# A change to a kernel

A Trainium2 kernel in Tile for eight cores. Each change is traced through the code before it is run; then its result is given, and at the end why.

## The inputs

From the reference program:

~~~python
kernel_name = 'mk_flamingo_gated_d1_seqx_r2_3d3e7c'
~~~

The reference program's inputs, by name, type and shape, before any split over the cores:

~~~text
x: bfloat16 [8, 224, 1024]
ctx_2048: bfloat16 [8, 750, 1024]
g_xattn: bfloat16 [1]
g_ffn: bfloat16 [1]
L0_xattn_Wq: bfloat16 [1024, 1024]
L0_xattn_Wk: bfloat16 [1024, 1024]
L0_xattn_Wv: bfloat16 [1024, 1024]
L0_ffn_w1: bfloat16 [2816, 1024]
L0_ffn_w2: bfloat16 [2816, 1024]
L0_ffn_w3: bfloat16 [1024, 2816]
~~~

## The kernel

This version passes the check below.

~~~python
import math
from concourse import bass, mybir
from concourse.libnrt import PhysicalAddress, get_dma_mask_from_physical
from concourse.masks import make_identity
from concourse.replica_groups import logical_to_physical_core_id
F32 = mybir.dt.float32
BF = mybir.dt.bfloat16
ALU = mybir.AluOpType
ACT = mybir.ActivationFunctionType
AX = mybir.AxisListType
ET = mybir.EngineType
GROUPS = [list(range(8))]
CORES = ("core_a", "core_b", "hbm")
def input_shard_spec():
    return {
        "x": (CORES, None, None),
        "ctx_2048": (CORES, None, None),
        "L0_xattn_Wq": (None, CORES),
        "L0_xattn_Wk": (None, CORES),
        "L0_xattn_Wv": (None, CORES),
        "L0_ffn_w1": (None, CORES),
        "L0_ffn_w2": (None, CORES),
        "L0_ffn_w3": (CORES, None),
    }
D = 1024
T = 224
M = 750
H = 32
NT = 22
QT = (0, 96)
NEARLY = 3
TG = (37.5, 41.5, 43.7)
def kernel(tc, ins, outs):
    nc = tc.nc
    with tc.manual_schedule(engines={ET.PE, ET.Activation, ET.DVE, ET.SP, ET.Pool}):
        _body(tc, nc, ins, outs[0])
def _body(tc, nc, ins, out):
    x, ctx = ins["x"], ins["ctx_2048"]
    wg = [nc.dram_tensor(f"wg{i}", [8, 128, NT * 128], BF) for i in range(3)]
    def hold(inst, on):
        tc.add_manual_dep(
            inst.ins, on.ins.name,
            mybir.DependencyInfo(mybir.DependencyClass.Sync, mybir.DependencyReason.DATA), reason="order",
        )
    def copy(eng, o, i):
        if eng is nc.scalar:
            return nc.scalar.copy(out=o, in_=i)
        return eng.tensor_copy(out=o, in_=i)
    from contextlib import ExitStack
    es = ExitStack()
    with es:
        keep = es.enter_context(tc.sbuf_pool(name="keep", bufs=1))
        ident = keep.tile([128, 128], BF, name="ident")
        xt = keep.tile([128, 2, D], BF, name="xt")
        x1 = keep.tile([128, 2, D], F32, name="x1")
        xnT = keep.tile([128, 8, T], BF, name="xnT")
        gates = keep.tile([128, 2], F32, name="gates")
        sums = keep.tile([128, 2, H], F32, name="sums")
        st1 = keep.tile([128, 2, 2, 6], F32, name="st1")
        st2 = keep.tile([128, 2, 8, 6], F32, name="st2")
        blk = keep.tile([128, 128], BF, name="blk")
        cst = keep.tile([128, 3], F32, name="cst")
        ones_c = keep.tile([128, 128], F32, name="ones_c")
        th = keep.tile([128, 3, 2], F32, name="th")
        wc_early = [[keep.tile([128, 8, 256], BF, name=f"we{c}_{i}") for i in range(2)] for c in range(NEARLY)]
        ps_ctx = tc.psum_pool(name="ps", bufs=1)
        ps = ps_ctx.__enter__()
        att_ctx = tc.sbuf_pool(name="att", bufs=1)
        att = att_ctx.__enter__()
        ctxT = att.tile([128, 8, 768], BF, name="ctxT")
        wKa = att.tile([128, 8, 512], BF, name="wKa")
        wKb = att.tile([128, 8, 512], BF, name="wKb")
        wQ = att.tile([128, 8, D], BF, name="wQ")
        wV = att.tile([128, 8, D], BF, name="wV")
        kT = att.tile([128, 8, 768], BF, name="kT")
        qT = att.tile([128, 8, T], BF, name="qT")
        vA = att.tile([128, 6, H, 33], BF, name="vA")
        wraw = [att.tile([128, 8, 128], BF, name=f"wraw{i}") for i in range(3)]
        wTa = att.tile([128, 512], BF, name="wTa")
        wTb = att.tile([128, 512], BF, name="wTb")
        wTq = att.tile([128, D], BF, name="wTq")
        wTv = att.tile([128, D], BF, name="wTv")
        fr = [att.tile([128, NT, 128], BF, name=f"fr{i}") for i in range(3)]
        wT = fr
        g2 = att.tile([128, 2], BF, name="g2")
        ld_ctx = tc.sbuf_pool(name="ld", bufs=1)
        ld = ld_ctx.__enter__()
        cn = ld.tile([128, 6, D], BF, name="cn")
        wkv = ins["L0_xattn_Wk"][:, :].rearrange("(t p) d -> p t d", p=128)
        c3 = ctx[0, 0:640, :].rearrange("(t p) d -> p t d", p=128)
        nc.sync.dma_start(out=wraw[0][:, 0:4, :], in_=wkv[:, 0:4, :])
        nc.sync.dma_start(out=cn[:, 0:2, :], in_=c3[:, 0:2, :])
        nc.sync.dma_start(out=cn[:, 2:4, :], in_=c3[:, 2:4, :])
        nc.sync.dma_start(out=cn[:, 4, :], in_=c3[:, 4, :])
        nc.sync.dma_start(out=cn[0:110, 5, :], in_=ctx[0, 640:750, :])
        nc.sync.dma_start(out=wraw[0][:, 4:8, :], in_=wkv[:, 4:8, :])
        make_identity(nc, ident[:])
        nc.scalar.preload_act_table_set("natural_log_exp_and_others")
        nc.vector.memset(blk[:], 0.0)
        for i in range(4):
            nc.vector.memset(blk[32 * i : 32 * i + 32, 32 * i : 32 * i + 32], 1.0 / 32)
        for i, v in enumerate((1e-5, 1e-6, 0.0)):
            nc.vector.memset(cst[:, i : i + 1], v)
        nc.vector.memset(ones_c[:], 1.0)
        nc.vector.memset(ctxT[:, :, M:768], 0.0)
        nc.vector.memset(kT[:, :, M:768], 0.0)
        nc.vector.memset(vA[:, :, :, 32:33], 1.0)
        def transposes(src_list, kp=128):
            p = ps.tile([128, 8, 128], BF, name="tp", tag="pj", bufs=3)
            for j, s in enumerate(src_list):
                nc.tensor.transpose(p[:, j, 0:kp], s, ident[0:kp, 0:kp])
            return p
        def kv_evac(eng, dst, p, n):
            return copy(
                eng, dst.rearrange("p (s c) -> p s c", s=2), p[:, 0:n, :].rearrange("p t (c s) -> p s (t c)", s=2)
            )
        p = transposes([wraw[0][:, j, :] for j in range(4)])
        ev_a = kv_evac(nc.vector, wTa[:], p, 4)
        def tctx(t, eng):
            kp = 128 if t < 5 else 110
            p = transposes([cn[0:kp, t, 128 * j : 128 * j + 128] for j in range(8)], kp)
            copy(eng, ctxT[:, :, 128 * t : 128 * t + kp], p[:, :, 0:kp])
        for t in range(5):
            tctx(t, nc.scalar if t % 2 == 0 else nc.vector)
        p = transposes([wraw[0][:, 4 + j, :] for j in range(4)])
        ev_b = kv_evac(nc.vector, wTb[:], p, 4)
        tctx(5, nc.scalar)
        h = nc.sync.dma_start(out=wraw[1][:], in_=ins["L0_xattn_Wq"][:, :].rearrange("(t p) d -> p t d", p=128))
        hold(h, ev_a)
        nc.sync.dma_start(out=wraw[2][:], in_=ins["L0_xattn_Wv"][:, :].rearrange("(t p) d -> p t d", p=128))
        nc.sync.dma_start(out=xt[:, 0, :], in_=x[0, 0:128, :])
        nc.sync.dma_start(out=xt[:, 1, :], in_=x[0, 96:224, :])
        nc.sync.dma_start(out=g2[:, 0:1], in_=ins["g_xattn"][None, :].to_broadcast([128, 1]))
        nc.sync.dma_start(out=g2[:, 1:2], in_=ins["g_ffn"][None, :].to_broadcast([128, 1]))
        cc_ctx = tc.collective(replica_groups=GROUPS, shared_outs=[wKa[:], wKb[:], wQ[:]], sems=3)
        cc = cc_ctx.__enter__()
        def bcast(i, dst, src):
            inc = cc.remote_dma_broadcast_einops(dst[:], src[:], remote_sem=cc.sems[i], repeat="R p f -> S p R f")
            cc.wait_inc(cc.sems[i], inc, acquire=[dst[:]])
        bcast(0, wKa, wTa)
        bcast(1, wKb, wTb)
        for i, nm in enumerate(["L0_ffn_w1", "L0_ffn_w2"]):
            h = nc.sync.dma_start(out=fr[i][:], in_=ins[nm][:, :].rearrange("(t p) d -> p t d", p=128))
            if i == 0:
                hold(h, cc.triggers[1])
        nc.sync.dma_start(out=fr[2][:], in_=ins["L0_ffn_w3"][:, :].rearrange("p (t h) -> p t h", h=128))
        ld_ctx.__exit__(None, None, None)
        wk_ctx = tc.sbuf_pool(name="wk", bufs=1, reuse_waits="tile")
        wk = wk_ctx.__enter__()
        ops = []
        bufs = dict(pj=3, raw=3, sq=3, rr=2, qa=2, s=2, P=3, av=1)
        def op(eng, cost, fn, deps=(), prio=5.0, ready=0.0, alloc=(), free=()):
            o = dict(e=eng, c=cost, fn=fn, deps=list(deps), p=prio, r=ready, alloc=alloc, free=list(free), t=None, i=len(ops))
            ops.append(o)
            return o
        def pj(name):
            return ps.tile([128, 512], F32, name=name, tag="pj", bufs=3)
        def kv_of(g):
            if g < 4:
                return (wKa if g < 2 else wKb), 128 * (g % 2), 256
            return wV, 128 * (g - 4), 512
        def norm_ops(mm, h, dst, n, prio):
            def ev():
                h["raw"] = wk.tile([128, 375], BF, name="raw", tag="raw", bufs=3)
                nc.vector.tensor_copy(out=h["raw"][:, 0:n], in_=h["p"][:, 0:n])
                h["sq"] = wk.tile([128, 375], BF, name="sq", tag="sq", bufs=3)
                nc.vector.tensor_tensor(out=h["sq"][:, 0:n], in0=h["raw"][:, 0:n], in1=h["raw"][:, 0:n], op=ALU.mult)
            def bk():
                h["p2"] = pj("p2")
                nc.tensor.matmul(h["p2"][:, 0:n], lhsT=blk[:], rhs=h["sq"][:, 0:n], start=True, stop=True)
            def ln():
                h["r"] = wk.tile([128, 375], F32, name="rr", tag="rr", bufs=2)
                nc.scalar.activation(out=h["r"][:, 0:n], in_=h["p2"][:, 0:n], func=ACT.Ln, bias=cst[:, 1:2])
                nc.scalar.activation(out=h["r"][:, 0:n], in_=h["r"][:, 0:n], func=ACT.Exp, scale=-0.5)
            def mu():
                nc.vector.tensor_tensor(out=dst, in0=h["raw"][:, 0:n], in1=h["r"][:, 0:n], op=ALU.mult)
            f = n / 375.0
            o1 = op("D", 0.25 + 0.6 * f, ev, [mm], 1.0, alloc=("raw", "sq"), free=[("pj", mm)])
            o2 = op("P", 0.02 + 0.18 * f, bk, [o1], 0.0, alloc=("pj",), free=[("sq", o1)])
            o3 = op("A", 0.4 + 0.55 * f, ln, [o2], 0.5, alloc=("rr",), free=[("pj", o2)])
            return op("D", 0.1 + 0.38 * f, mu, [o3], 0.8, free=[("raw", o1), ("rr", o3)])
        def K(g, hf, prio, ready):
            h = {}
            c0 = 375 * hf
            def mm():
                w, o, _ = kv_of(g)
                h["p"] = pj("pp")
                for dt in range(8):
                    nc.tensor.matmul(
                        h["p"][:, 0:375], lhsT=w[:, dt, o : o + 128], rhs=ctxT[:, dt, c0 : c0 + 375],
                        start=dt == 0, stop=dt == 7,
                    )
            m = op("P", 1.57, mm, ready_deps.get(("w", g // 2), []), prio, ready, alloc=("pj",))
            return norm_ops(m, h, kT[:, g, c0 : c0 + 375], 375, prio)
        def Q(g, prio, deps):
            h = {}
            def mm():
                h["p"] = pj("pq")
                for dt in range(8):
                    nc.tensor.matmul(
                        h["p"][:, 0:T], lhsT=wQ[:, dt, 128 * g : 128 * g + 128], rhs=xnT[:, dt, :],
                        start=dt == 0, stop=dt == 7,
                    )
            m = op("P", 0.95, mm, deps, prio, T_WQ, alloc=("pj",))
            return norm_ops(m, h, qT[:, g, :], T, prio)
        def V(j, kt, prio, ready):
            h = {}
            def mm():
                w, _, s_ = kv_of(2 * j)
                o = s_ + 256 * (j - 2 if j >= 2 else 0)
                h["p"] = pj("pv")
                for dt in range(8):
                    nc.tensor.matmul(
                        h["p"][:, 0:256], lhsT=ctxT[:, dt, 128 * kt : 128 * kt + 128], rhs=w[:, dt, o : o + 256],
                        start=dt == 0, stop=dt == 7,
                    )
            def ev():
                nc.vector.tensor_copy(
                    out=vA[:, kt, 8 * j : 8 * j + 8, 0:32],
                    in_=h["p"][:, 0:256].rearrange("p (h c) -> p h c", c=32),
                )
            m = op("P", 1.09, mm, ready_deps.get(("w", j), []), prio, ready, alloc=("pj",))
            return op("D", 0.36, ev, [m], 1.0, free=[("pj", m)])
        Ps = {}
        s_all = ps.tile([128, 4, 2, 256], F32, name="s_all")
        def S(g, kt, deps):
            sv = s_all[:, :, kt % 2, 0:T]
            def mm():
                if kt == 0:
                    Ps[g] = wk.tile([128, 4, 6, T], BF, name="P", tag="P", bufs=3)
                for i in range(4):
                    nc.tensor.matmul(
                        sv[:, i, :],
                        lhsT=kT[32 * i : 32 * i + 32, g, 128 * kt : 128 * kt + 128],
                        rhs=qT[32 * i : 32 * i + 32, g, :],
                        start=True, stop=True, tile_position=(32 * i, 0),
                    )
            def ex():
                nc.scalar.activation(out=Ps[g][:, :, kt, :], in_=sv, func=ACT.Exp, scale=32.0**-0.5)
            m = op("P", 0.23, mm, deps, 1.0 + 0.01 * g, alloc=("s", "P") if kt == 0 else ("s",))
            return m, op("A", 0.82, ex, [m], 1.0, free=[("s", m)])
        def AV(g, p0, deps):
            h = {}
            def mm():
                P = Ps[g]
                o = h["o"] = ps.tile([128, 2, 4, 64], F32, name="o", tag="av", bufs=1)
                for q in range(2):
                    for i in range(4):
                        for kt in range(6):
                            kp = 128 if kt < 5 else 110
                            nc.tensor.matmul(
                                o[:, q, i, 0:33],
                                lhsT=P[0:kp, i, kt, QT[q] : QT[q] + 128],
                                rhs=vA[0:kp, kt, 4 * g + i, :],
                                start=kt == 0, stop=kt == 5,
                            )
            def epi():
                o = h["o"]
                sm = sums[:, :, 4 * g : 4 * g + 4]
                nc.vector.tensor_copy(out=sm, in_=o[:, :, :, 32])
                rg = wk.tile([128, 2, 4], F32, name="rg", tag="rg", bufs=2)
                nc.vector.reciprocal(out=rg[:], in_=sm)
                nc.vector.tensor_scalar(out=rg[:], in0=rg[:], scalar1=gates[:, 0:1], scalar2=None, op0=ALU.mult)
                tmp = wk.tile([128, 2, 4, 32], F32, name="tmp", tag="tmp", bufs=1)
                nc.vector.tensor_tensor(
                    out=tmp[:], in0=o[:, :, :, 0:32], in1=rg[:].unsqueeze(3).to_broadcast([128, 2, 4, 32]), op=ALU.mult
                )
                nc.vector.tensor_tensor(
                    out=x1[:, :, 128 * g : 128 * g + 128],
                    in0=tmp[:].rearrange("p q i c -> p q (i c)"),
                    in1=xt[:, :, 128 * g : 128 * g + 128], op=ALU.add,
                )
                for q in range(2):
                    nc.vector.bn_stats(out=st2[:, q, g, :], in_=x1[:, q, 128 * g : 128 * g + 128])
            m = op("P", 1.38, mm, deps, 2.0, alloc=("av",), free=[("P", p0)])
            op("D", 2.05, epi, [m], 3.0, free=[("av", m)])
            return m
        def ln_stats(src, stats, pool):
            mv = pool.tile([128, 2, 2], F32, name="mv", tag="mv", bufs=1)
            rs = pool.tile([128, 2], F32, name="rs", tag="rs", bufs=1)
            xn = pool.tile([128, 2, D], BF, name="xn", tag="xn", bufs=1)
            for q in range(2):
                nc.vector.bn_aggr(out=mv[:, q, :], in_=stats[:, q, :, :].rearrange("p a b -> p (a b)"))
            nc.scalar.activation(out=rs[:], in_=mv[:, :, 1], func=ACT.Ln, bias=cst[:, 0:1])
            nc.scalar.activation(out=rs[:], in_=rs[:], func=ACT.Exp, scale=-0.5)
            for q in range(2):
                nc.vector.tensor_scalar(
                    out=xn[:, q, :], in0=src[:, q, :], scalar1=mv[:, q, 0:1], scalar2=rs[:, q : q + 1],
                    op0=ALU.subtract, op1=ALU.mult,
                )
            return xn
        def ln_T(xn, q):
            o0, c0 = ((0, 0), (32, 128))[q]
            p = transposes([xn[:, q, 128 * j : 128 * j + 128] for j in range(8)])
            copy((nc.vector, nc.scalar)[q], xnT[:, :, c0 : c0 + 128 - o0], p[:, :, o0:128])
        ready_deps = {}
        T_WKB, T_WQ, T_FR, T_WV = 27.2, 33.2, (37.2, 41.2, 43.4), 49.8
        def tr_ops(srcs, evac, eng, ecost, prio, deps=(), ready=0.0, eprio=1.2):
            h = {}
            def mm():
                h["p"] = transposes(srcs())
            n = op("P", 0.08 + 0.067 * evac[1], mm, deps, prio, ready, alloc=("pj",))
            return op(eng, ecost, lambda: evac[0](h["p"]), [n], eprio, free=[("pj", n)])
        def tq_ev(p):
            copy(nc.scalar, wTq[:], p[:].rearrange("p t o -> p (t o)"))
            bcast(2, wQ, wTq)
            cc_ctx.__exit__(None, None, None)
        o_tq = tr_ops(lambda: [wraw[1][:, j, :] for j in range(8)], (tq_ev, 8), "A", 0.95, 0.1, ready=21.2, eprio=0.1)
        def tv_ev(p):
            kv_evac(nc.vector, wTv[:], p, 8)
            with tc.collective(replica_groups=GROUPS, shared_outs=[wV[:]], sems=1) as c1:
                inc = c1.remote_dma_broadcast_einops(wV[:], wTv[:], remote_sem=c1.sems[0], repeat="R p f -> S p R f")
                c1.wait_inc(c1.sems[0], inc, acquire=[wV[:]])
        o_tv = tr_ops(
            lambda: [wraw[2][:, j, :] for j in range(8)], (tv_ev, 8), "D", 1.2, 3.0, deps=[o_tq], ready=30.0, eprio=1.2
        )
        def ln1s(q):
            for c in range(2):
                nc.vector.bn_stats(out=st1[:, q, c, :], in_=xt[:, q, 512 * c : 512 * c + 512])
        ls = [op("D", 1.25, lambda q=q: ln1s(q), (), 1.5, 23.4 + 0.8 * q) for q in range(2)]
        lnh = {}
        def l1():
            lnh["mv"] = wk.tile([128, 2, 2], F32, name="mv1", tag="mv", bufs=1)
            for q in range(2):
                nc.vector.bn_aggr(out=lnh["mv"][:, q, :], in_=st1[:, q, :, :].rearrange("p a b -> p (a b)"))
        def l2():
            lnh["rs"] = wk.tile([128, 2], F32, name="rs1", tag="rs", bufs=1)
            lnh["ge"] = att.tile([128, 2], F32, name="ge")
            nc.scalar.activation(out=lnh["rs"][:], in_=lnh["mv"][:, :, 1], func=ACT.Ln, bias=cst[:, 0:1])
            nc.scalar.activation(out=lnh["rs"][:], in_=lnh["rs"][:], func=ACT.Exp, scale=-0.5)
            nc.scalar.activation(out=lnh["ge"][:], in_=g2[:], func=ACT.Exp, scale=2.0)
        def l3(q):
            if q == 0:
                lnh["xn"] = wk.tile([128, 2, D], BF, name="xn1", tag="xn", bufs=1)
            nc.vector.tensor_scalar(
                out=lnh["xn"][:, q, :], in0=xt[:, q, :], scalar1=lnh["mv"][:, q, 0:1], scalar2=lnh["rs"][:, q : q + 1],
                op0=ALU.subtract, op1=ALU.mult,
            )
        def l4():
            ge = lnh["ge"]
            nc.vector.tensor_scalar(out=ge[:], in0=ge[:], scalar1=1.0, scalar2=None, op0=ALU.add)
            nc.vector.reciprocal(out=ge[:], in_=ge[:])
            nc.vector.tensor_scalar(out=gates[:], in0=ge[:], scalar1=-2.0, scalar2=1.0, op0=ALU.mult, op1=ALU.add)
        o1 = op("D", 0.3, l1, ls, 0.5)
        o2 = op("A", 0.55, l2, [o1], 0.2)
        o3 = op("D", 0.65, lambda: l3(0), [o2], 0.5)
        o4 = op("D", 0.65, lambda: l3(1), [o3], 0.5)
        op("D", 0.4, l4, [o2], 2.0)
        xtr = []
        for q in range(2):
            o0, c0 = ((0, 0), (32, 128))[q]
            def xe(p, q=q, o0=o0, c0=c0):
                copy((nc.vector, nc.scalar)[q], xnT[:, :, c0 : c0 + 128 - o0], p[:, :, o0:128])
            xtr.append(
                tr_ops(
                    lambda q=q: [lnh["xn"][:, q, 128 * j : 128 * j + 128] for j in range(8)], (xe, 8),
                    "DA"[q], (0.65, 0.75)[q], 0.5, deps=[(o3, o4)[q]], eprio=0.6,
                )
            )
        part = att.tile([128, 8], F32, name="part")
        nc.vector.memset(part[:, 6:8], 0.0)
        def gsum(i, c):
            if c == 1:
                nc.vector.tensor_reduce(
                    out=part[:, 2 * i + c : 2 * i + c + 1], in_=fr[i][:, 11 * c : 11 * c + 11, :], axis=AX.XY,
                    op=ALU.add, apply_absolute_value=True,
                )
                return
            junk = wk.tile([128, 11, 128], BF, name="junk", tag="qa", bufs=2)
            nc.scalar.activation(
                out=junk[:], in_=fr[i][:, 11 * c : 11 * c + 11, :], func=ACT.Abs,
                accum_out=part[:, 2 * i + c : 2 * i + c + 1],
            )
        o_gs = []
        for i in range(3):
            for c in range(2):
                o = op("AD"[c], (1.4, 1.6)[c], lambda i=i, c=c: gsum(i, c), (), 0.3, T_FR[i], alloc=(("qa",), ())[c])
                if c == 0:
                    o["free"].append(("qa", o))
                o_gs.append(o)
        gh = {}
        def gp1():
            gh["pg"] = pj("pg")
            nc.tensor.matmul(gh["pg"][0:1, 0:8], lhsT=ones_c[:, 0:1], rhs=part[:], start=True, stop=True)
        def gp2():
            gp = keep.tile([1, 8], F32, name="gp")
            nc.vector.tensor_copy(out=gp[:], in_=gh["pg"][0:1, 0:8])
            gh["gall"] = gall = keep.tile([1, 8, 8], F32, name="gall")
            with tc.collective(replica_groups=GROUPS, shared_outs=[gall[:]], sems=1, stream="g") as c2:
                inc = c2.remote_dma_broadcast_einops(gall[:], gp[:], remote_sem=c2.sems[0], repeat="R p f -> S p R f")
                c2.wait_inc(c2.sems[0], inc, acquire=[gall[:]])
        def gp3():
            gs = gh["gs"] = keep.tile([1, 4], F32, name="gs")
            nc.vector.tensor_reduce(
                out=gs[:], in_=gh["gall"][:].rearrange("p r (f c) -> p f r c", c=2), axis=AX.XY, op=ALU.add
            )
        def gp4():
            gh["pg2"] = pj("pg2")
            nc.tensor.matmul(gh["pg2"][:, 0:4], lhsT=ones_c[0:1, :], rhs=gh["gs"][:], start=True, stop=True)
        def gp5():
            gsb = keep.tile([128, 3], F32, name="gsb")
            nc.vector.tensor_scalar(
                out=gsb[:], in0=gh["pg2"][:, 0:3], scalar1=1.0 / (2816 * 1024), scalar2=1e-8, op0=ALU.mult, op1=ALU.add
            )
            for s, v in ((0, 0.5), (1, -0.5)):
                nc.vector.tensor_scalar(out=th[:, :, s], in0=gsb[:], scalar1=v, scalar2=None, op0=ALU.mult)
        a1 = op("P", 0.1, gp1, o_gs, 0.0, alloc=("pj",))
        a2 = op("D", 0.15, gp2, [a1], 0.0, free=[("pj", a1)])
        a3 = op("X", 5.5, lambda: None, [a2])
        a4 = op("D", 0.2, gp3, [a3], 0.0)
        a5 = op("P", 0.1, gp4, [a4], 0.0, alloc=("pj",))
        o_th = op("D", 0.5, gp5, [a5], 0.0, free=[("pj", a5)])
        o_fT = {}
        for i in range(3):
            for t0 in (0, 8, 16):
                n = min(8, NT - t0)
                def fe(p, i=i, t0=t0, n=n):
                    copy(nc.vector, wT[i][:, t0 : t0 + n, :], p[:, 0:n, :])
                o_fT[i, t0] = tr_ops(
                    lambda i=i, t0=t0, n=n: [fr[i][:, t0 + k, :] for k in range(n)], (fe, n), "D", 0.6, 4.0 + i,
                    deps=o_gs[2 * i : 2 * i + 2], eprio=1.4,
                )
        fcc = {}
        qh = {}
        def qsend(i):
            if not fcc:
                fcc["ctx"] = tc.collective(replica_groups=GROUPS, shared_outs=[w[:] for w in wg], sems=3, stream="g")
                fcc["cc"] = fcc["ctx"].__enter__()
            c3_ = fcc["cc"]
            inc = c3_.remote_dma_broadcast_einops(
                wg[i][:, :, :], wT[i][:].rearrange("p t f -> p (t f)"), remote_sem=c3_.sems[i], repeat="R p f -> S R p f"
            )
            c3_.wait_inc(c3_.sems[i], inc, acquire=[wg[i][:, :, :]])
            if i == 2:
                fcc["ctx"].__exit__(None, None, None)
            if i == 1:
                for cq in range(NEARLY):
                    load_w12(wc_early[cq], cq)
        def quant(i, c, step):
            v = wT[i][:, 11 * c : 11 * c + 11, :]
            if step == 0:
                qh[i, c] = wk.tile([128, 11, 128], BF, name="qa", tag="qa", bufs=2)
                nc.vector.tensor_scalar(out=qh[i, c][:], in0=v, scalar1=th[:, i, 1:2], scalar2=None, op0=ALU.is_lt)
            elif step == 1:
                nc.vector.tensor_scalar(out=v, in0=v, scalar1=th[:, i, 0:1], scalar2=None, op0=ALU.is_gt)
            else:
                nc.vector.tensor_tensor(out=v, in0=v, in1=qh[i, c][:], op=ALU.subtract)
                if c == 1:
                    qsend(i)
        pq_ = None
        for i in range(3):
            for c in range(2):
                dps = [o_th] + [o_fT[i, t0] for t0 in (0, 8, 16)] + ([pq_] if pq_ else [])
                b1 = op("D", 0.56, lambda i=i, c=c: quant(i, c, 0), dps, 2.5, alloc=("qa",))
                b2 = op("D", 0.56, lambda i=i, c=c: quant(i, c, 1), [b1], 2.5)
                pq_ = op("D", 0.86, lambda i=i, c=c: quant(i, c, 2), [b2], 2.5, free=[("qa", b1)])
        def load_w12(tiles, c):
            for i in range(2):
                nc.sync.dma_start(
                    out=tiles[i][:], in_=wg[i][:, :, 256 * c : 256 * c + 256].rearrange("r p f -> p r f")
                )
        xv = op("X", 0.0, lambda: None, [o_tv], ready=T_WV)
        ready_deps[("w", 2)] = ready_deps[("w", 3)] = [xv]
        heavy = "K0 V0 K1 Q0 Q1 K2 Q2 K3 Q3 V1 K4 Q4 K5 Q5 V2 K6 Q6 K7 Q7 V3".split()
        kq, vv = {}, {}
        for n, u in enumerate(heavy):
            g = int(u[1])
            pr = 10.0 + n
            if u[0] == "K":
                for hf in range(2):
                    kq["K", g, hf] = K(g, hf, pr, 19.0 if g < 2 else T_WKB if g < 4 else 0.0)
            elif u[0] == "Q":
                kq["Q", g] = Q(g, pr, xtr)
            else:
                for kt in range(6):
                    vv[g, kt] = V(g, kt, pr, 19.0 if g == 0 else T_WKB if g == 1 else 0.0)
        prev = []
        for g in range(8):
            exs = []
            for kt in range(6):
                need = [kq["Q", g]] + [kq["K", g, hf] for hf in range(2) if kt == 2 or (kt < 2) == (hf == 0)]
                m, e = S(g, kt, need + prev)
                prev = [m]
                exs.append(e)
                if kt == 0:
                    p0 = m
            AV(g, p0, exs + [vv[g // 2, kt] for kt in range(6)])
        free_at = dict(P=19.1, D=18.3, A=19.1, X=0.0)
        rel = {k: [] for k in bufs}
        slot = {}
        todo = list(ops)
        order = []
        LAT = 0.22
        while todo:
            best = None
            per = {}
            for o in todo:
                if any(d["t"] is None for d in o["deps"]):
                    continue
                st = max(free_at[o["e"]] if o["e"] != "X" else 0.0, o["r"])
                for d in o["deps"]:
                    st = max(st, d["t"] + d["c"] + (LAT if d["e"] != o["e"] else 0.06))
                ok = True
                for rg_ in o["alloc"]:
                    k = len(rel[rg_]) - bufs[rg_]
                    if k >= 0:
                        if rel[rg_][k] is None:
                            ok = False
                            break
                        st = max(st, rel[rg_][k] + LAT)
                if ok:
                    per.setdefault(o["e"], []).append((st, o))
            assert per, [o["i"] for o in todo]
            for e, lst in per.items():
                m0 = min(z[0] for z in lst)
                st, o = min((z for z in lst if z[0] <= m0 + 0.05), key=lambda z: (z[1]["p"], z[1]["i"]))
                if best is None or st < best[0]:
                    best = (st, o)
            st, o = best
            o["t"] = st
            todo.remove(o)
            order.append(o)
            if o["e"] != "X":
                free_at[o["e"]] = st + o["c"]
            for rg_ in o["alloc"]:
                slot[rg_, o["i"]] = len(rel[rg_])
                rel[rg_].append(None)
            for rg_, src_ in o["free"]:
                rel[rg_][slot[rg_, src_["i"]]] = st + o["c"]
        for o in order:
            o["fn"]()
        xn2 = ln_stats(x1, st2, wk)
        ln_T(xn2, 0)
        ln_T(xn2, 1)
        wk_ctx.__exit__(None, None, None)
        att_ctx.__exit__(None, None, None)
        ps_ctx.__exit__(None, None, None)
        fp = es.enter_context(tc.sbuf_pool(name="ffn", bufs=1, reuse_waits="tile"))
        ps2 = es.enter_context(tc.psum_pool(name="ps2", bufs=1, reuse_waits="tile"))
        hT = fp.tile([128, NT, T], BF, name="hT")
        w3 = fp.tile([128, 8, NT, 128], BF, name="w3")
        wts = dict(enumerate(wc_early))
        for c in range(NEARLY, 11):
            wts[c] = [fp.tile([128, 8, 256], BF, name=f"wc{i}", tag=f"wc{i}", bufs=4) for i in range(2)]
            load_w12(wts[c], c)
        for dc in range(2):
            for c in range(11):
                nc.sync.dma_start(
                    out=w3[:, 4 * dc : 4 * dc + 4, 2 * c : 2 * c + 2, :].rearrange("p r t d -> p r (t d)"),
                    in_=wg[2][4 * dc : 4 * dc + 4, :, 256 * c : 256 * c + 256].rearrange("r p f -> p r f"),
                )
        def up(t):
            w = wts[t // 2]
            o = 128 * (t % 2)
            u = ps2.tile([128, 2, T], F32, name="u", tag="u", bufs=4)
            for i in range(2):
                for dt in range(8):
                    nc.tensor.matmul(
                        u[:, i, :], lhsT=w[i][:, dt, o : o + 128], rhs=xnT[:, dt, :], start=dt == 0, stop=dt == 7
                    )
            sg = fp.tile([128, T], F32, name="sg", tag="sg", bufs=3)
            nc.scalar.activation(out=sg[:], in_=u[:, 0, :], func=ACT.Sigmoid)
            nc.vector.tensor_tensor(out=hT[:, t, :], in0=sg[:], in1=u[:, 1, :], op=ALU.mult)
        for t in range(NT):
            up(t)
        pieces = ((0, 0, 512), (1, 0, 512), (0, 512, 256), (0, 768, 256), (1, 512, 256), (1, 768, 256))
        gat = [nc.dram_tensor(f"gat{i}", [8, 112, n], BF) for i, (q, _, n) in enumerate(pieces)]
        with tc.collective(
            replica_groups=GROUPS, shared_outs=[g[:, :, :] for g in gat], sems=len(pieces), stream="o"
        ) as cc:
            for i, (q, c0, n) in enumerate(pieces):
                y = ps2.tile([128, 512], F32, name="y", tag="y", bufs=4)
                for t in range(NT):
                    nc.tensor.matmul(
                        y[:, 0:n], lhsT=hT[:, t, QT[q] : QT[q] + 128],
                        rhs=w3[:, c0 // 128 : (c0 + n) // 128, t, :],
                        start=t == 0, stop=t == NT - 1,
                    )
                obc = fp.tile([128, n], BF, name="obc", tag=f"obc{i}")
                nc.vector.scalar_tensor_tensor(
                    out=obc[:], in0=y[:, 0:n], scalar=gates[:, 1:2], in1=x1[:, q, c0 : c0 + n], op0=ALU.mult, op1=ALU.add,
                )
                r0, o0, rows = 16 * q, 112 * q, 112
                for arm in tc.SwitchCoreId([ET.Pool, ET.SP], n=128):
                    rank = arm.logical % 8
                    phys = [logical_to_physical_core_id(arm.logical - rank + r, arm.node_id_4) for r in range(8)]
                    masks = [get_dma_mask_from_physical(phys[r], phys[0]) for r in range(8)]
                    if rank == 0:
                        if i == 0:
                            cc.wait_entry_barrier(synchronizes=[])
                        cc.wait_inc(
                            cc.sems[i], sum(bin(m).count("1") for m in masks[1:]), acquire=[gat[i][:, :, :]]
                        )
                        nc.sync.dma_start(out=out[0, o0 : o0 + rows, c0 : c0 + n], in_=obc[r0 : r0 + rows, :])
                        nc.sync.dma_start(out=out[1:8, o0 : o0 + rows, c0 : c0 + n], in_=gat[i][1:8, :, :])
                    else:
                        pa = PhysicalAddress.from_phys(phys[0], node_id=arm.node_id_4)
                        cc.remote_dma(
                            gat[i][rank, :, :], obc[r0 : r0 + rows, :], remote_sem=cc.sems[i],
                            pid=pa.pnc, routing_id=pa.rid, dma_engine_mask=masks[rank],
                        )
~~~

## The check

Each version is built for the chip and then run in the instruction-level simulator with its race detector on. The run must end, and the outputs must be finite and agree with the reference within bounds. A version can fail by a data race, a semaphore race, a deadlock, NaN or inf, wrong values, a read of memory that it has not written, or a refusal by the build. The simulator fills memory that was never written with NaN and refuses most reads of bytes that still belong to an earlier tile. Tile gives a tile its slot at its first write; tiles of one tag take their slots in the order in which the code first writes them, while other ready work may be reordered; a deadlock over slots is found when the kernel is built. The race detector takes semaphore waits and drains, with what follows from them, as order. Queue order serves between TensorE's matmuls and transposes, except in the row-tile case below; on another engine it does not order a compute instruction's write after an earlier compute instruction's read, whatever the distance. It also counts as data races, when nothing orders them, two engines on one PSUM bank and 32-partition quadrant, reads included; two matmuls from different row tiles of one tiling mode into one bank and quadrant; and two Pool instructions in which different Q7 cores both read or both write the same 16 partitions, the cores being counted from each operand's start partition. A wait on an engine's compute instruction covers its earlier compute instructions. Most reads of SBUF or PSUM bytes last written under another tensor's name are refused, padding included.

## Change 1, to the kernel above

~~~diff
--- before.py
+++ after.py
@@ -223,20 +223,27 @@
             return op("D", 0.36, ev, [m], 1.0, free=[("pj", m)])
         Ps = {}
         s_all = ps.tile([128, 4, 2, 256], F32, name="s_all")
+        s_mm, s_ex = ([], []), ([], [])
         def S(g, kt, deps):
             sv = s_all[:, :, kt % 2, 0:T]
             def mm():
                 if kt == 0:
                     Ps[g] = wk.tile([128, 4, 6, T], BF, name="P", tag="P", bufs=3)
                 for i in range(4):
-                    nc.tensor.matmul(
+                    ins_ = nc.tensor.matmul(
                         sv[:, i, :],
                         lhsT=kT[32 * i : 32 * i + 32, g, 128 * kt : 128 * kt + 128],
                         rhs=qT[32 * i : 32 * i + 32, g, :],
                         start=True, stop=True, tile_position=(32 * i, 0),
                     )
+                    for e_ in s_ex[1 - kt % 2][-3:]:
+                        tc.declare_no_dep(ins_.ins, e_.ins, reason="other half of the bank")
+                    s_mm[kt % 2].append(ins_)
             def ex():
-                nc.scalar.activation(out=Ps[g][:, :, kt, :], in_=sv, func=ACT.Exp, scale=32.0**-0.5)
+                ins_ = nc.scalar.activation(out=Ps[g][:, :, kt, :], in_=sv, func=ACT.Exp, scale=32.0**-0.5)
+                for e_ in s_mm[1 - kt % 2][-12:]:
+                    tc.declare_no_dep(ins_.ins, e_.ins, reason="other half of the bank")
+                s_ex[kt % 2].append(ins_)
             m = op("P", 0.23, mm, deps, 1.0 + 0.01 * g, alloc=("s", "P") if kt == 0 else ("s",))
             return m, op("A", 0.82, ex, [m], 1.0, free=[("s", m)])
         def AV(g, p0, deps):
~~~

### Trace

1. The diff touches S(g, kt) only. It adds the lists s_mm and s_ex, one pair per half.
   - In mm, each matmul handle is kept, and `declare_no_dep` is called against the last 3 exps of the other half.
   - In ex, the activation handle is kept, and `declare_no_dep` is called against the last 12 matmuls of the other half.
   - Memory touched: `s_all`, in PSUM. No tag, shape, semaphore or index of an access changes.

2. Where do the two halves lie? `s_all = ps.tile([128, 4, 2, 256], F32)` is 4 x 2 x 256 x 4 = 8192 bytes per partition, which is four 2 KiB banks. One index i is 2 x 256 x 4 = 2048 bytes, exactly one bank. The parity index `kt % 2` moves 1024 bytes inside that bank. So bank i holds bytes 0..895 for even kt (T = 224, 224 x 4 = 896) and 1024..1919 for odd kt.

3. Who uses those banks? The matmul for i writes `sv[:, i, :]`, with lhsT of 128 columns, so all 128 partitions and all four quadrants of bank i are written. The activation reads `in_=sv`, which is all four banks on all 128 partitions. Hence every S matmul and every S exp share a bank and quadrant, whatever the parity. The bytes of the two halves are disjoint.

4. Do the matmuls conflict among themselves? Bank i is written only from row tile (32i, 0), so no two row tiles share a bank, and TensorE queue order serves. `start=True, stop=True` on each means that clearing the other half's written bits loses nothing, since nothing accumulates. This closes by the `tile_position=(32 * i, 0)` line.

5. Are the values and the lists sound? `ins_` is bound before use; the empty lists at the first trip give empty slices. 12 matmuls are 3 trips of 4, and 3 exps are 3 trips, all of the opposite parity. Same-parity pairs are never named, so exp kt still follows matmuls kt, and matmuls kt+2 still follow exp kt. The definition of `declare_no_dep` is left out; by its name and the `reason` text it drops the tracked edge between the two instructions.

6. First trips, g = 0. The list scheduler gives "s" two slots, so the matmuls of kt=1 may be emitted before or after exp 0.
   - If they come after: exp 0 is in `s_ex[0][-3:]`, so the edge from exp 0 to the matmuls of kt=1 is dropped.
   - If they come before: the four matmuls are in `s_mm[1][-12:]`, so the edge from them to exp 0 is dropped.
   Either way exp 0 waits only on the matmuls of kt=0, and the matmuls of kt=1 need neither exp 0 nor its half.

7. Does another chain order them? Middle trip: matmuls kt=2 wait for exp 0 (same half). Exp 1 waits for matmuls kt=1. Matmuls kt=2 are later on the TensorE queue than kt=1, so exp 1's wait does not cover them. Exp 1 is later on the ScalarE queue than exp 0, so the matmuls' wait does not cover it. `[m]` and `prev = [m]` in the list are emission order for Python only and create no semaphore.

8. Could neighbouring work order them by chance? Ln activations read pj banks and make ScalarE wait on TensorE at some places, and AV waits on the exps. Over 8 groups x 6 trips such waits would have to fall between every neighbouring pair. The last trips (g = 7, kt=4 and 5) have heavy work largely done, and exp 4 against matmuls kt=5 has no line that orders it. At the group border, kt=5 of g and kt=0 of g+1 have opposite parities too, so the same holds.

9. Is the overlap harmful though the bytes are disjoint? The Trainium skill's PSUM page states that a TensorE write and a ScalarE read on one bank and quadrant collide even at disjoint columns, that the hardware does not arbitrate, and that colliding readers get wrong data. The check counts two engines on one bank and quadrant as a data race.

10. Other places: P tiles, qT, kT and vA keep their tracked edges, since those pairs are not S matmul against opposite exp in any shared SBUF bytes. No wait cycle can arise from removing edges, and no space is added.

11. Weighing: the dropped edges were what kept TensorE and ScalarE apart in banks 0..3 of `s_all`, and exp kt against matmuls kt+1 is left unordered. A PSUM bank conflict is forecast as the first failure. The remaining doubt lies in the unseen definition of `declare_no_dep`.

Verdict before the run: it fails with a data race (chance of passing: 6 in 100).

### Result

The version failed with a data race.

~~~text
concourse.bass_interp.WorkerRaceCondition: Worker process crashed during simulation: 1 (exit code 1), 2 (exit code 1), 4 (exit code 1), 5 (exit code 1), 6 (exit code 1), 8 (exit code 1)
Worker 1 raised bass_rust.PsumBankConflict: PSUM bank conflict (core 0): Activation READ(s_all_261) and the earlier PE WRITE(s_all_261) both use PSUM bank 3, partitions 0-31, and nothing orders them: the earlier instruction is PE instruction #440 and engine Activation is only synchronized with PE instructions through #438. Two engines may not access one 2048-byte PSUM bank within the same 32-partition quadrant at the same time, reads included and whether or not their bytes overlap (here partitions 0-127 on PE and 0-127 on Activation): the bank is one single-ported RAM per partition and the har [cut]
Prior Instruction I-549 :  PE Matmult out=[dt.float32@s_all_261_set+256:[[2048, 128], [1, 224]]] in=[dt.bfloat16@qT_129_set:[[1792, 32], [1, 224]], dt.bfloat16@kT_128_set+128:[[6144, 32], [1, 128]]] start_tensor_calc=True stop_tensor_calc=True tile_size=(32, 128) tile_position=(0, 0) ldweights=False  layer=timed_kernel
Current Instruction I-557 : ACT Activation wait:S[PE_88]>=219 out=[dt.bfloat16@P_543_set:[[5376, 128], [1344, 4], [1, 224]]] in=[dt.float32@s_all_261_set:[[2048, 128], [512, 4], [1, 224]], 0, 0.1767766952966369, 0] func=ActivationFunctionType.Exp  update:S[Activation_88]++1 layer=timed_kernel
Prior Instruction Traceback:
File "kernel.py", line 36, in kernel
_body(tc, nc, ins, outs[0])
File "kernel.py", line 538, in _body
o["fn"]()
F
~~~

## Trying a fix

Steps 3, 7 and 9 found this fault: Activation I-557 reads from offset 0 of s_all_261, PE I-549 (#440) writes at +256, both in bank 3, with Activation synchronized only through #438. The repair here gives opposite halves separate banks, keeping one row tile per bank; eight banks forbid doubling s_all.

~~~diff
--- before.py
+++ after.py
@@ -226,12 +226,14 @@
         s_mm, s_ex = ([], []), ([], [])
         def S(g, kt, deps):
-            sv = s_all[:, :, kt % 2, 0:T]
+            h0, k0 = 2 * (kt % 2), kt - kt % 2
+            sv = s_all[:, h0 : h0 + 2, :, 0:T]
             def mm():
                 if kt == 0:
                     Ps[g] = wk.tile([128, 4, 6, T], BF, name="P", tag="P", bufs=3)
-                for i in range(4):
+                for j in range(4):
+                    i, k = h0 + j % 2, j // 2
                     ins_ = nc.tensor.matmul(
-                        sv[:, i, :],
-                        lhsT=kT[32 * i : 32 * i + 32, g, 128 * kt : 128 * kt + 128],
+                        s_all[:, i, k, 0:T],
+                        lhsT=kT[32 * i : 32 * i + 32, g, 128 * (k0 + k) : 128 * (k0 + k) + 128],
                         rhs=qT[32 * i : 32 * i + 32, g, :],
                         start=True, stop=True, tile_position=(32 * i, 0),
@@ -241,5 +243,7 @@
                     s_mm[kt % 2].append(ins_)
             def ex():
-                ins_ = nc.scalar.activation(out=Ps[g][:, :, kt, :], in_=sv, func=ACT.Exp, scale=32.0**-0.5)
+                ins_ = nc.scalar.activation(
+                    out=Ps[g][:, h0 : h0 + 2, k0 : k0 + 2, :], in_=sv, func=ACT.Exp, scale=32.0**-0.5
+                )
                 for e_ in s_mm[1 - kt % 2][-12:]:
                     tc.declare_no_dep(ins_.ins, e_.ins, reason="other half of the bank")
~~~

Each trip now takes two heads and two key tiles: even trips use the first two banks of s_all, odd trips the last two, so the dropped edges name disjoint banks. Each bank keeps one row tile. Six trips of four matmuls still cover all 24 score blocks, and the K deps hold, trip 3 through prev. PSUM space is unchanged. The risk is the activation's pattern with three free dimensions, which should build. Chance of passing: 88 in 100.

The patched version passed the check.

The pass confirms that the activation with three free dimensions builds, and that the regrouped halves raise no conflict and keep the values right; the patched version was not run on a chip. The patch cures the fault: opposite trips touch different banks, so their overlap stays. It gives up the trip that holds one key tile for all four heads: a trip now uses two row tiles, not four. `need` for kt = 3 names only K half 1, while that trip also reads key tile 2; `prev` covers the list order.

## Why change 1 failed

The deciding rule stands in the message and on the Trainium skill's PSUM page: one bank and quadrant must not be used by two engines at once, even on disjoint bytes. Before the change, Tile's tracked edges kept the two parities apart. Overlapping on a chip, the pair would raise PSUM_COLLISION and mostly give wrong reads; a chip was not run.

The trace in hindsight. Steps 6 and 9 decided it. Step 6 allowed two emission orders and found the edge dropped in both. The result shows the second: the kt = 1 matmuls came before exp 0, and the exp's own loop removed the edge. Step 9 gave the rule that disjoint bytes do not help.

Step 5 rested on the name `declare_no_dep`, whose definition is left out; the result bears out that it drops the wait. In step 8 "heavy work largely done" at the last trips was a guess; the reported failure came in group 0, so that run says nothing of the later pairs. The patched version keeps the declarations and passes, so with the halves in separate banks they name no pair that needs an order.

To carry over. When a change drops a tracked dependency between PSUM accesses of two different engines, reads included, because the bytes differ, check whether both share a 2 KiB bank and a 32-partition quadrant. If so, disjoint columns do not make the edge removable; only another chain of waits or drains that orders the pair does.
